# Second PSUM bank for the probability transposes of the last batch item in the attention phase, with the PE filler matmuls moved to another bank

A Trainium2 kernel in raw Bass, reviewed for correctness before it was run.

## The reference

~~~python
import numpy as np
import jax
import jax.numpy as jnp
def _softmax(x, axis=-1):
    return jax.nn.softmax(x, axis=axis)
def _gelu(x):
    return jax.nn.gelu(x, approximate=True)
def _silu(x):
    return jax.nn.silu(x)
def _sigmoid(x):
    return jax.nn.sigmoid(x)
def _layernorm(x, axis=-1, eps=1e-05):
    m = jnp.mean(x, axis=axis, keepdims=True)
    v = jnp.var(x, axis=axis, keepdims=True)
    return (x - m) / jnp.sqrt(v + eps)
def _scatter_add(tgt, idx, src, axis=0):
    return tgt.at[idx].add(src)
def _segment_sum(src, seg, n):
    return jax.ops.segment_sum(src, seg, n)
kernel_name = 'mk_flamingo_gated_d2_seqx_r4_b09ec0'
def setup_inputs(seed: int=0):
    np.random.seed(seed)
    _w = jnp.asarray
    def _rec_inputs():
        import jax
        import jax.numpy as jnp
        _rk = jax.random.key(seed)
        x = -0.0005146 + 1 * jax.random.normal(jax.random.fold_in(_rk, 1), (32, 256, 256), jnp.float32)
        _lenS = 256 - jax.random.randint(jax.random.fold_in(_rk, 7), (32,), 0, max(1, 256 // 4) + 1, jnp.int32)
        _lenS2 = 120 - jax.random.randint(jax.random.fold_in(_rk, 8), (32,), 0, max(1, 120 // 4) + 1, jnp.int32)
        _ctx_1024P = jax.random.normal(jax.random.fold_in(_rk, 11), (32, 16, 256), jnp.float32)
        _ctx_1024c = jax.random.dirichlet(jax.random.fold_in(_rk, 511), 0.3 * jnp.ones((16,), jnp.float32), (32, 120))
        _ctx_1024t = jnp.einsum('bsk,bkd->bsd', _ctx_1024c, _ctx_1024P)
        _ctx_1024t = _ctx_1024t * jax.lax.rsqrt(jnp.mean(jnp.square(_ctx_1024t)) + 1e-12) * 0.953939
        ctx_1024 = -0.000125008 + 0.999885 * (_ctx_1024t + 0.3 * jax.random.normal(jax.random.fold_in(_rk, 611), (32, 120, 256), jnp.float32))
        _validS = jnp.arange(256)[None, :] < _lenS[:, None]
        _validS2 = jnp.arange(120)[None, :] < _lenS2[:, None]
        _causal = jnp.tril(jnp.ones((256, 256), dtype=bool))
        mask_BxS2_bf1 = jnp.ones((32, 120), dtype=bool)
        _g = jax.random.normal(jax.random.fold_in(_rk, 9001), (2, 2), jnp.float32)
        _g = jnp.sign(_g) * jnp.maximum(jnp.abs(_g), 1.0) + (_g == 0) * 1.0
        g_xattn = _g[0]
        g_ffn = _g[1]
        return (x, ctx_1024, mask_BxS2_bf1, g_xattn, g_ffn)
    x, ctx_1024, mask_BxS2_bf1, g_xattn, g_ffn = _rec_inputs()
    def _L0_xattn_setup():
        import jax, jax.numpy as jnp
        import numpy as np
        H, DH = (8, 64)
        EPS = 1e-05
        def _ln(x, g, b):
            m = x.mean(-1, keepdims=True)
            v = ((x - m) ** 2).mean(-1, keepdims=True)
            return (x - m) / jnp.sqrt(v + EPS) * g + b
        key = jax.random.key(seed)
        ks = jax.random.split(key, 5)
        B, N, L, D = (4, 2048, 128, 256)
        inner = H * DH
        return {'x': jax.random.normal(ks[0], (B, N, D), jnp.float32), 'latents': jax.random.normal(ks[1], (B, L, D), jnp.float32), 'mask': jnp.ones((B, N), dtype=bool), 'g_x': jnp.ones((D,), jnp.float32), 'b_x': jnp.zeros((D,), jnp.float32), 'g_l': jnp.ones((D,), jnp.float32), 'b_l': jnp.zeros((D,), jnp.float32), 'w_q': jax.random.normal(ks[2], (D, inner), jnp.float32) * D ** (-0.5), 'w_kv': jax.random.normal(ks[3], (D, 2 * inner), jnp.float32) * D ** (-0.5), 'w_out': jax.random.normal(ks[4], (inner, D), jnp.float32) * inner ** (-0.5), 'g_o': jnp.ones((D,), jnp.float32), 'b_o': jnp.zeros((D,), jnp.float32)}
    _L0_xattn_all = _L0_xattn_setup()
    _L0_xattn_in = {k: v for k, v in _L0_xattn_all.items() if k in ('g_x', 'b_x', 'g_l', 'b_l', 'w_q', 'w_kv', 'w_out', 'g_o', 'b_o')}
    del _L0_xattn_all
    def _L0_ffn_setup():
        import jax, jax.numpy as jnp
        import numpy as np
        E = 8
        K = 2
        CAPACITY_FACTOR = 1.25
        key = jax.random.key(seed)
        ks = jax.random.split(key, 4)
        B, T, C, H = (8, 512, 256, 1024)
        x = jax.random.normal(ks[0], (B, T, C), jnp.float32)
        Wr = jax.random.normal(ks[1], (C, E), jnp.float32) * 0.02
        br = jnp.zeros((E,), jnp.float32)
        W1 = jax.random.normal(ks[2], (E, C, H), jnp.float32) * 0.02
        b1 = jnp.zeros((E, H), jnp.float32)
        W2 = jax.random.normal(ks[3], (E, H, C), jnp.float32) * 0.02
        b2 = jnp.zeros((E, C), jnp.float32)
        return {'x': x, 'Wr': Wr, 'br': br, 'W1': W1, 'b1': b1, 'W2': W2, 'b2': b2}
    _L0_ffn_all = _L0_ffn_setup()
    _L0_ffn_in = {k: v for k, v in _L0_ffn_all.items() if k in ('Wr', 'br', 'W1', 'b1', 'W2', 'b2')}
    del _L0_ffn_all
    def _L1_xattn_setup():
        import jax, jax.numpy as jnp
        import numpy as np
        DIM = 256
        NUM_HEADS = 16
        HEAD_DIM = DIM // NUM_HEADS
        B, L = (4, 1024)
        def _heads(x):
            Bb, Ll, _ = x.shape
            return x.reshape(Bb, Ll, NUM_HEADS, HEAD_DIM).transpose(0, 2, 1, 3)
        key = jax.random.key(seed)
        ks = jax.random.split(key, 11)
        s = 1.0 / np.sqrt(DIM)
        inp = {'q_seq': jax.random.normal(ks[0], (B, L, DIM), jnp.float32), 'k_seq': jax.random.normal(ks[1], (B, L, DIM), jnp.float32), 'v_seq': jax.random.normal(ks[2], (B, L, DIM), jnp.float32), 'Wq': jax.random.normal(ks[3], (DIM, DIM), jnp.float32) * s, 'bq': jax.random.normal(ks[4], (DIM,), jnp.float32) * s, 'Wk': jax.random.normal(ks[5], (DIM, DIM), jnp.float32) * s, 'bk': jax.random.normal(ks[6], (DIM,), jnp.float32) * s, 'Wv': jax.random.normal(ks[7], (DIM, DIM), jnp.float32) * s, 'bv': jax.random.normal(ks[8], (DIM,), jnp.float32) * s, 'Wo': jax.random.normal(ks[9], (DIM, DIM), jnp.float32) * s, 'bo': jax.random.normal(ks[10], (DIM,), jnp.float32) * s, 'extract_common': 1}
        return inp
    _L1_xattn_all = _L1_xattn_setup()
    _L1_xattn_in = {k: v for k, v in _L1_xattn_all.items() if k in ('Wq', 'bq', 'Wk', 'bk', 'Wv', 'bv', 'Wo', 'bo')}
    del _L1_xattn_all
    def _L1_ffn_setup():
        import jax, jax.numpy as jnp
        import numpy as np
        from jax import lax
        H = 256
        E = 8
        E_MLP = E - 4
        TOP_K = 2
        I = 128
        KC = 4
        SHARED_SCALE = 1.0
        key = jax.random.key(seed)
        ks = jax.random.split(key, 8)
        B, S = (4, 1024)
        s_h = 1.0 / np.sqrt(H)
        s_i = 1.0 / np.sqrt(I)
        return {'hidden_states': jax.random.normal(ks[0], (B, S, H), dtype=jnp.float32), 'Wr': jax.random.normal(ks[1], (H, E), dtype=jnp.float32) * s_h, 'router_bias': jnp.zeros((E,), dtype=jnp.float32), 'Wg': jax.random.normal(ks[2], (E_MLP, H, I), dtype=jnp.float32) * s_h, 'Wu': jax.random.normal(ks[3], (E_MLP, H, I), dtype=jnp.float32) * s_h, 'Wd': jax.random.normal(ks[4], (E_MLP, I, H), dtype=jnp.float32) * s_i, 'conv_w': jax.random.normal(ks[5], (KC, 1, H), dtype=jnp.float32) * (1.0 / np.sqrt(KC)), 'conv_b': jnp.zeros((H,), dtype=jnp.float32)}
    _L1_ffn_all = _L1_ffn_setup()
    _L1_ffn_in = {k: v for k, v in _L1_ffn_all.items() if k in ('Wr', 'router_bias', 'Wg', 'Wu', 'Wd', 'conv_w', 'conv_b')}
    del _L1_ffn_all
    return {'x': x, 'ctx_1024': ctx_1024, 'mask_BxS2_bf1': mask_BxS2_bf1, 'g_xattn': g_xattn, 'g_ffn': g_ffn, 'L0_xattn_g_x': _L0_xattn_in['g_x'], 'L0_xattn_b_x': _L0_xattn_in['b_x'], 'L0_xattn_g_l': _L0_xattn_in['g_l'], 'L0_xattn_b_l': _L0_xattn_in['b_l'], 'L0_xattn_w_q': _L0_xattn_in['w_q'], 'L0_xattn_w_kv': _L0_xattn_in['w_kv'], 'L0_xattn_w_out': _L0_xattn_in['w_out'], 'L0_xattn_g_o': _L0_xattn_in['g_o'], 'L0_xattn_b_o': _L0_xattn_in['b_o'], 'L0_ffn_Wr': _L0_ffn_in['Wr'], 'L0_ffn_br': _L0_ffn_in['br'], 'L0_ffn_W1': _L0_ffn_in['W1'], 'L0_ffn_b1': _L0_ffn_in['b1'], 'L0_ffn_W2': _L0_ffn_in['W2'], 'L0_ffn_b2': _L0_ffn_in['b2'], 'L1_xattn_Wq': _L1_xattn_in['Wq'], 'L1_xattn_bq': _L1_xattn_in['bq'], 'L1_xattn_Wk': _L1_xattn_in['Wk'], 'L1_xattn_bk': _L1_xattn_in['bk'], 'L1_xattn_Wv': _L1_xattn_in['Wv'], 'L1_xattn_bv': _L1_xattn_in['bv'], 'L1_xattn_Wo': _L1_xattn_in['Wo'], 'L1_xattn_bo': _L1_xattn_in['bo'], 'L1_ffn_Wr': _L1_ffn_in['Wr'], 'L1_ffn_router_bias': _L1_ffn_in['router_bias'], 'L1_ffn_Wg': _L1_ffn_in['Wg'], 'L1_ffn_Wu': _L1_ffn_in['Wu'], 'L1_ffn_Wd': _L1_ffn_in['Wd'], 'L1_ffn_conv_w': _L1_ffn_in['conv_w'], 'L1_ffn_conv_b': _L1_ffn_in['conv_b']}
def reference(x, ctx_1024, mask_BxS2_bf1, g_xattn, g_ffn, L0_xattn_g_x, L0_xattn_b_x, L0_xattn_g_l, L0_xattn_b_l, L0_xattn_w_q, L0_xattn_w_kv, L0_xattn_w_out, L0_xattn_g_o, L0_xattn_b_o, L0_ffn_Wr, L0_ffn_br, L0_ffn_W1, L0_ffn_b1, L0_ffn_W2, L0_ffn_b2, L1_xattn_Wq, L1_xattn_bq, L1_xattn_Wk, L1_xattn_bk, L1_xattn_Wv, L1_xattn_bv, L1_xattn_Wo, L1_xattn_bo, L1_ffn_Wr, L1_ffn_router_bias, L1_ffn_Wg, L1_ffn_Wu, L1_ffn_Wd, L1_ffn_conv_w, L1_ffn_conv_b):
    import jax
    import jax.numpy as jnp
    def _L0_xattn_ref(x, latents, mask, g_x, b_x, g_l, b_l, w_q, w_kv, w_out, g_o, b_o):
        import jax, jax.numpy as jnp
        import numpy as np
        H, DH = (8, 64)
        EPS = 1e-05
        def _ln(x, g, b):
            m = x.mean(-1, keepdims=True)
            v = ((x - m) ** 2).mean(-1, keepdims=True)
            return (x - m) / jnp.sqrt(v + EPS) * g + b
        B, Lq = (latents.shape[0], latents.shape[1])
        scale = DH ** (-0.5)
        xn = _ln(x, g_x, b_x)
        ln = _ln(latents, g_l, b_l)
        q = ln @ w_q
        kv_in = jnp.concatenate([xn, ln], axis=1)
        k, v = jnp.split(kv_in @ w_kv, 2, axis=-1)
        split = lambda t: t.reshape(t.shape[0], t.shape[1], H, DH).transpose(0, 2, 1, 3)
        q, k, v = (split(q) * scale, split(k), split(v))
        sim = jnp.einsum('bhid,bhjd->bhij', q, k)
        m = jnp.concatenate([mask, jnp.ones((B, Lq), dtype=bool)], axis=1)[:, None, None, :]
        sim = jnp.where(m, sim, -jnp.finfo(sim.dtype).max)
        attn = jax.nn.softmax(sim, axis=-1)
        out = jnp.einsum('bhij,bhjd->bhid', attn, v)
        out = out.transpose(0, 2, 1, 3).reshape(B, Lq, H * DH)
        return _ln(out @ w_out, g_o, b_o)
    def _L0_ffn_ref(x, Wr, br, W1, b1, W2, b2):
        import jax, jax.numpy as jnp
        import numpy as np
        E = 8
        K = 2
        CAPACITY_FACTOR = 1.25
        B, T, C = x.shape
        cap = max(1, int(T / E * CAPACITY_FACTOR))
        probs = jax.nn.softmax(x @ Wr + br, axis=-1)
        topk_p, topk_e = jax.lax.top_k(probs, K)
        e_flat = topk_e.reshape(B, T * K)
        p_flat = topk_p.reshape(B, T * K)
        oh = jax.nn.one_hot(e_flat, E, dtype=jnp.int32)
        pos_all = jnp.cumsum(oh, axis=1) - oh
        pos = jnp.take_along_axis(pos_all, e_flat[:, :, None], axis=2)[:, :, 0]
        keep = pos < cap
        b_idx = jnp.arange(B)[:, None]
        flat_idx = (e_flat * B + b_idx) * cap + jnp.minimum(pos, cap - 1)
        x_rep = jnp.broadcast_to(x[:, :, None, :], (B, T, K, C)).reshape(B, T * K, C)
        buf = jnp.zeros((E * B * cap, C), x.dtype).at[flat_idx.reshape(-1)].add((x_rep * keep[:, :, None].astype(x.dtype)).reshape(-1, C))
        buf = buf.reshape(E, B * cap, C)
        h = jax.nn.relu(jnp.einsum('enc,ech->enh', buf, W1) + b1[:, None, :])
        y = jnp.einsum('enh,ehc->enc', h, W2) + b2[:, None, :]
        y_tok = y.reshape(E * B * cap, C)[flat_idx.reshape(-1)].reshape(B, T * K, C)
        y_tok = y_tok * (p_flat * keep.astype(x.dtype))[:, :, None]
        return y_tok.reshape(B, T, K, C).sum(axis=2)
    def _L1_xattn_ref(q_seq, k_seq, v_seq, Wq, bq, Wk, bk, Wv, bv, Wo, bo, extract_common):
        import jax, jax.numpy as jnp
        import numpy as np
        DIM = 256
        NUM_HEADS = 16
        HEAD_DIM = DIM // NUM_HEADS
        B, L = (4, 1024)
        def _heads(x):
            Bb, Ll, _ = x.shape
            return x.reshape(Bb, Ll, NUM_HEADS, HEAD_DIM).transpose(0, 2, 1, 3)
        Q = _heads(q_seq @ Wq.T + bq)
        K = _heads(k_seq @ Wk.T + bk)
        V = _heads(v_seq @ Wv.T + bv)
        K_probs = jax.nn.softmax(K, axis=2)
        context = jnp.einsum('bhld,bhle->bhde', K_probs, V)
        attended = jnp.einsum('bhld,bhde->bhle', Q, context)
        if extract_common:
            target = attended
        else:
            target = V - attended
        Bb, _, Ll, _ = target.shape
        target = target.transpose(0, 2, 1, 3).reshape(Bb, Ll, DIM)
        return target @ Wo.T + bo
    def _L1_ffn_ref(hidden_states, Wr, router_bias, Wg, Wu, Wd, conv_w, conv_b):
        import jax, jax.numpy as jnp
        import numpy as np
        from jax import lax
        H = 256
        E = 8
        E_MLP = E - 4
        TOP_K = 2
        I = 128
        KC = 4
        SHARED_SCALE = 1.0
        B, S, Hd = hidden_states.shape
        T = B * S
        x = hidden_states.reshape(T, Hd)
        scores = jax.nn.sigmoid(x @ Wr)
        _, idx = lax.top_k(scores + router_bias, TOP_K)
        w = jnp.take_along_axis(scores, idx, axis=-1)
        w = w / (jnp.sum(w, axis=-1, keepdims=True) + 1e-09)
        cw = jnp.zeros((T, E), dtype=x.dtype).at[jnp.arange(T)[:, None], idx].add(w)
        g = jnp.einsum('th,ehi->tei', x, Wg)
        u = jnp.einsum('th,ehi->tei', x, Wu)
        hid = jax.nn.silu(g) * u
        mlp_out = jnp.einsum('tei,eih->teh', hid, Wd)
        routed = jnp.einsum('te,teh->th', cw[:, :E_MLP], mlp_out)
        routed = routed + cw[:, E_MLP:E_MLP + 1] * x
        routed = routed + cw[:, E_MLP + 2:E_MLP + 3] * x
        routed = routed + cw[:, E_MLP + 3:E_MLP + 4] * jax.nn.relu(x)
        routed = routed.reshape(B, S, Hd)
        shared = lax.conv_general_dilated(hidden_states, conv_w, window_strides=(1,), padding=[(KC - 1, 0)], dimension_numbers=('NHC', 'HIO', 'NHC'), feature_group_count=Hd) + conv_b
        return routed + SHARED_SCALE * shared
    x = x + jnp.tanh(g_xattn[0]) * _L0_xattn_ref(ctx_1024, _layernorm(x, axis=-1), mask_BxS2_bf1, L0_xattn_g_x, L0_xattn_b_x, L0_xattn_g_l, L0_xattn_b_l, L0_xattn_w_q, L0_xattn_w_kv, L0_xattn_w_out, L0_xattn_g_o, L0_xattn_b_o)
    x = x + jnp.tanh(g_ffn[0]) * _L0_ffn_ref(_layernorm(x, axis=-1), L0_ffn_Wr, L0_ffn_br, L0_ffn_W1, L0_ffn_b1, L0_ffn_W2, L0_ffn_b2)
    x = x + jnp.tanh(g_xattn[1]) * _L1_xattn_ref(_layernorm(x, axis=-1), ctx_1024, ctx_1024, L1_xattn_Wq, L1_xattn_bq, L1_xattn_Wk, L1_xattn_bk, L1_xattn_Wv, L1_xattn_bv, L1_xattn_Wo, L1_xattn_bo, 1)
    x = x + jnp.tanh(g_ffn[1]) * _L1_ffn_ref(_layernorm(x, axis=-1), L1_ffn_Wr, L1_ffn_router_bias, L1_ffn_Wg, L1_ffn_Wu, L1_ffn_Wd, L1_ffn_conv_w, L1_ffn_conv_b)
    return x
_drawn_inputs = setup_inputs
def setup_inputs(seed=0):
    import zlib
    import numpy as np
    out = dict(_drawn_inputs(seed))
    spreads = {'g_ffn': (-1.0, 0.2),
     'L0_xattn_g_x': (1.0, 0.2),
     'L0_xattn_b_x': (0.0, 0.1),
     'L0_xattn_g_l': (1.0, 0.2),
     'L0_xattn_b_l': (0.0, 0.1),
     'L0_xattn_g_o': (1.0, 0.2),
     'L0_xattn_b_o': (0.0, 0.1),
     'L0_ffn_br': (0.0, 0.328),
     'L0_ffn_b1': (0.0, 0.746),
     'L0_ffn_b2': (0.0, 0.448),
     'L1_ffn_router_bias': (0.0, 0.1),
     'L1_ffn_conv_b': (0.0, 0.1)}
    factors = {'L0_ffn_W1': 2.961, 'L1_xattn_bk': 8.0}
    for name, (base, spread) in spreads.items():
        noise = np.random.default_rng([zlib.crc32(name.encode()), seed]).standard_normal(out[name].shape)
        drawn = base * np.exp(spread * noise) if base else spread * noise
        out[name] = jnp.asarray(drawn.astype(out[name].dtype))
    for name, factor in factors.items():
        out[name] = (out[name] * factor).astype(out[name].dtype)
    return out
~~~

## The kernel before

This version passed the check below.

Parts that the change does not touch are left out, as marked.

~~~python
from contextlib import ExitStack
import numpy as np
import concourse.bass as bass
from concourse import mybir
F32 = mybir.dt.float32
F32R = mybir.dt.float32r
BF16 = mybir.dt.bfloat16
U8 = mybir.dt.uint8
U16 = mybir.dt.uint16
U32 = mybir.dt.uint32
ALU = mybir.AluOpType
ACT = mybir.ActivationFunctionType
AX = mybir.AxisListType
B, S, D = 32, 256, 256
C = 120
P = 128
KD = D // P
QT = S // P
H0, DH = 8, 64
INNER = H0 * DH
KI = INNER // P
NKV = C + S
EPS = 1e-5
E0, CAP = 8, max(1, int(S / 8 * 1.25))
SLOTS = B * CAP
HID = 1024
KH = HID // P
HD1 = 16
E1, EM = 8, 4
KC = 4
MASKED = 1e30
NOWHERE = 1 << 20
PASSES = ((0, 0), (0, 1), (1, 0))
# ... lines 34 to 46 left out
def split_product(nc, out, stationary, moving, tiles, start=True, stop=True):
# ... lines 48 to 51 left out
    return last
def keep_busy(nc, bank, stationary, moving, times):
    for _ in range(times):
        nc.tensor.matmul(bank, stationary, moving, start=True, stop=True)
# ... lines 56 to 65 left out
N_SOFT = 14
N_ROUTE = 11
def routing(nc, t, keep, ctx):
    def sb(name, shape, dt=F32):
        return ctx.enter_context(nc.sbuf_tensor("r_" + name, shape, dt))
    def sem(name):
        return ctx.enter_context(nc.semaphore("r_" + name))
# ... lines 73 to 169 left out
    def out_norm(eng, b, p):
        eng.wait_ge(rs1_ok, b + 1)
        eng.wait_ge(xb_ok, b + 1)
        at_least(eng, x1_out[p], 16 * (b // 2))
        eng.wait_ge(y1_ok, QT * (b + 1))
        for k in range(QT):
            nc.vector.scalar_tensor_tensor(x1[:, p, k], y1[:, k], rs1[:, k:k + 1], xb[:, k],
# ... lines 177 to 256 left out
    def router_turn(eng, b, p):
        eng.wait_ge(x2h_ok, QT * (b + 1))
        if isinstance(b, int) and b == B - 1:
            eng.wait_ge(route, N_ROUTE * (b - 1) + 1)
        else:
            eng.wait_ge(att_lo, KI * (b + 1) + 2)
        for k in range(KD):
            for i in range(QT):
                last = nc.tensor.transpose(values[:, k * S + i * P:k * S + (i + 1) * P],
                                           x2h[:, p, i, k * P:(k + 1) * P], ident[:])
        last.then_inc(rT_ok, 1)
    def router_logits(eng, b):
# ... lines 269 to 271 left out
        for i in range(QT):
            for k in range(KD):
                last = nc.tensor.matmul(values[:, i * E0:(i + 1) * E0], rT[:, k, i * P:(i + 1) * P],
                                        wr[:, k], start=k == 0, stop=k == KD - 1)
        last.then_inc(logit_ok, 1)
    def router_count(eng, b):
# ... lines 278 to 280 left out
        for i in range(QT):
            for k in range(i + 1):
                last = nc.tensor.matmul(values[:, i * E0:(i + 1) * E0], tri[:, 0 if k == i else 1],
                                        ohs[:, k], start=k == 0, stop=k == i)
        last.then_inc(count_ok, 1)
    keep["routing"] = {
        "ident": ident, "values": values, "tri": tri, "iota_e": iota_e, "slot0": slot0, "br": br, "wr": wr,
        "tgate": tgate, "minus_half": minus_half, "y1": y1, "xb": xb, "x1": x1, "mv1": mv1,
        "small_in": small_in, "att_lo": att_lo, "mv1_ok": mv1_ok, "y1_ok": y1_ok, "xb_ok": xb_ok, "x1_ok": x1_ok,
        "x1_out": x1_out, "soft": soft, "route": route, "x2h_ok": x2h_ok, "logit_ok": logit_ok,
        "store": store, "rsqrt": rsqrt, "norm1": norm1, "norm2": norm2, "dispatch": dispatch,
# ... lines 292 to 296 left out
def attend(nc, t, keep):
    ctx = ExitStack()
    with ctx:
        def sb(name, shape, dt=F32):
            return ctx.enter_context(nc.sbuf_tensor(name, shape, dt))
        def pb(name, shape):
            return ctx.enter_context(nc.psum_tensor(name, shape, F32))
        sems = []
        def sem(name):
            sems.append(ctx.enter_context(nc.semaphore(name)))
            return sems[-1]
        r = keep["routing"]
        ident, values, tri, iota_e, slot0, br, wr, tgate, minus_half, y1, xb, x1, mv1 = (r[n] for n in (
            "ident", "values", "tri", "iota_e", "slot0", "br", "wr", "tgate", "minus_half", "y1", "xb", "x1", "mv1"))
        small_in, att_lo, mv1_ok, y1_ok, xb_ok, x1_ok, x1_out, soft, route, x2h_ok, logit_ok = (r[n] for n in (
            "small_in", "att_lo", "mv1_ok", "y1_ok", "xb_ok", "x1_ok", "x1_out", "soft", "route", "x2h_ok", "logit_ok"))
        sent = keep["sent"]
        store, rsqrt, norm1, norm2, dispatch = (r[n] for n in ("store", "rsqrt", "norm1", "norm2", "dispatch"))
# ... lines 315 to 345 left out
        rden = sb("a_rden", [P, 4, 2])
        prob = sb("a_prob", [P, 4, 2, NKV])
        probT = sb("a_probT", [P, 2, 2, 3, S])
        att2 = sb("a_att2", [P, 2, KI, S], F32R)
        zeros = sb("a_zeros", [P, QT * D])
        stage_q = prob[:].rearrange("p s a n -> p (s a n)")[:, 0:KD * INNER].rearrange("p (k n) -> p k n", k=KD)
        stage_o = x1[:].rearrange("p a k d -> p (a k) d")
        stats1 = sb("a_stats1", [P, QT, 6])
        score = [pb(f"a_score{i}", [P, 512]) for i in range(4)]
        turned = pb("a_turned", [P, 512])
        work = [pb(f"a_work{i}", [P, 512]) for i in range(2)]
        SCORE_AT = tuple((u % 2 * 2, u % 2 * 2 + 1) for u in range(8))
        w_in = [sem(f"a_w_in{i}") for i in range(4)]
# ... lines 359 to 361 left out
        const_g = sem("a_const_g")
        waited = sem("a_waited")
        gate_ok = sem("a_gate_ok")
        zero_ok = sem("a_zero_ok")
        zeroed = sem("a_zeroed")
        xn_in = [sem(f"a_xn_in{i}") for i in range(2)]
        cn_in = [sem(f"a_cn_in{i}") for i in range(2)]
        xr_in = [sem(f"a_xr_in{i}") for i in range(2)]
        stats_ok, mv_ok, var_ok, rs_ok, xh_ok = (sem("a_" + s) for s in
                                                 ("stats_ok", "mv_ok", "var_ok", "rs_ok", "xh_ok"))
        xT_ok, cT_ok, kvx_ok, kvc_ok = (sem("a_" + s) for s in ("xT_ok", "cT_ok", "kvx_ok", "kvc_ok"))
        kvin_hi, kvin_lo = sem("a_kvin_hi"), sem("a_kvin_lo")
        k_made, k_hi, q_made, q_hi, v_made, v_ok = (sem("a_" + s) for s in (
            "k_made", "k_hi", "q_made", "q_hi", "v_made", "v_ok"))
        mrow_ok, rden_ok = sem("a_mrow_ok"), sem("a_rden_ok")
        score_ok, nmax_ok, exp_ok, norm_ok, turned_ok, prob_ok = (
            [sem(f"a_{s}{a}") for a in range(2)] for s in ("score_ok", "nmax_ok", "exp_ok", "norm_ok", "turned_ok",
                                                "prob_ok"))
        pv_made, att_hi = (sem("a_" + s) for s in ("pv_made", "att_hi"))
        out_ok, stats1_ok = (sem("a_" + s) for s in ("out_ok", "stats1_ok"))
        NG = 2 * KI
        VALUE_ROWS = ((0, C, C + P), (1, C + P, NKV), (2, 0, C))
        N_CLEAR = E0 * SLOTS // (P * 10)
        LAST = 3
        turned_keys = turned[:, 0:3 * P].rearrange("p (j q) -> p j q", j=3)
        def live(b, last=B):
            return not isinstance(b, int) or 0 <= b < last
        def here(b):
            return live(b, B - 1)
        def routed(b):
            return live(b, B - 2)
        ctx.callback(zero_semaphores, nc, sems)
        block = ctx.enter_context(nc.Block())
        def all_steps(eng, step):
            for s in range(B + LAST):
                step(s, s % 2)
        @block.sync
        def _(eng):
            def load(b, p):
                at_least(eng, xh_ok, 3 * (b - 1))
                eng.dma_start(xn[:, p], t["x"][bass.ds(b, 1)].rearrange("o (k p) d -> p (o k) d", p=P)) \
                    .then_inc(xn_in[p], 16)
                if not (isinstance(b, int) and b == 0):
                    eng.dma_start(cn[0:C, p], t["ctx"][bass.ds(b, 1)].rearrange("o c d -> c (o d)")) \
                        .then_inc(cn_in[p], 16)
            load(0, 0)
            eng.dma_start(stage_q, t["w_q"].rearrange("(k p) n -> p k n", p=P)).then_inc(w_in[0], 16)
            for n in range(2):
                eng.dma_start(stage_kv[:, :, n * INNER:(n + 1) * INNER],
# ... lines 411 to 510 left out
        def _(eng):
            eng.dma_start(cn[0:C, 0], t["ctx"][0]).then_inc(cn_in[0], 16)
            eng.dma_start(ident[:], t["ident"]).then_inc(first_in, 16)
            for i, name in enumerate(("g_l", "b_l", "g_x", "b_x")):
                eng.dma_start(aff[:, i], t[name]).then_inc(first_in, 16)
            eng.wait_ge(w_in[0], 16)
            nc.scalar.activation(wq[:, 0], stage_q, ACT.Copy).then_inc(w_high, 1)
            eng.wait_ge(w_in[1], 16)
            nc.scalar.activation(wkv[:, 0, :, 0:INNER], stage_kv[:, :, 0:INNER], ACT.Copy).then_inc(w_high, 1)
            eng.wait_ge(first_in, 16 * N_FIRST)
            def standardise(b, p):
# ... lines 522 to 529 left out
            def affine_x(b):
                eng.wait_ge(xT_ok, b + 1)
                at_least(eng, kvin_lo, 2 * b - 1)
                for k in range(KD):
                    nc.scalar.activation(kvin[:, k, C:NKV], work[0][:, k * S:(k + 1) * S], ACT.Identity,
                                         bias=aff[:, 1, k:k + 1], scale=aff[:, 0, k:k + 1]).then_inc(kvx_ok, 1)
            def affine_c(b):
# ... lines 537 to 541 left out
            def kvin_high(b, p, part):
                lo, hi, made = ((C, NKV, kvx_ok), (0, C, kvc_ok))[part]
                eng.wait_ge(made, KD * (b + 1))
                at_least(eng, k_made, KI * (b - 1))
                at_least(eng, q_made, 2 * (b - 1))
                at_least(eng, v_made, 3 * (b - 1))
                nc.scalar.activation(kvin2[:, p, 0, :, lo:hi], kvin[:, :, lo:hi], ACT.Copy).then_inc(kvin_hi, 1)
            def k_high(b, p, m):
                eng.wait_ge(k_made, KI * b + m + 1)
                for a in range(2):
                    at_least(eng, score_ok[a], NG * (b - 1))
                nc.scalar.activation(kT[:, p, m], work[0][:, 0:NKV], ACT.Copy).then_inc(k_hi, 1)
            def q_high(b, p, i):
                eng.wait_ge(q_made, 2 * b + 2 - i)
                for a in range(2):
                    at_least(eng, score_ok[a], NG * (b - 1))
                nc.scalar.activation(qT[:, p, 2 * i:2 * i + 2], work[1][:].rearrange("p (m s) -> p m s", m=2),
                                     ACT.Copy, scale=DH ** -0.5).then_inc(q_hi, 1)
            def v_out(b, p, j):
                eng.wait_ge(v_made, 3 * b + 3 - j)
                at_least(eng, pv_made, KI * (b - 1))
                rows = C if j == 2 else P
                nc.scalar.activation(vo[0:rows, p, j].rearrange("p m a d -> p (m a d)"),
                                     work[0 if j == 0 else 1][0:rows], ACT.Copy).then_inc(v_ok, 1)
            def exps(b, u, a):
                eng.wait_ge(nmax_ok[a], NG * b + u + 1)
                nc.scalar.activation(prob[:, u % 4, a], prob[:, u % 4, a], ACT.Exp,
                                     bias=nmax[:, u % 4, a:a + 1], scale=-1.0,
                                     accum_out=den[:, u % 4, a:a + 1]).then_inc(exp_ok[a], 1)
            def turned_out(b, u, a):
                eng.wait_ge(turned_ok[a], NG * b + u + 1)
                at_least(eng, pv_made, KI * b + u // 2 - 1)
                nc.scalar.activation(probT[:, u // 2 % 2, a, :, u % 2 * P:(u % 2 + 1) * P], turned_keys, ACT.Copy) \
                    .then_inc(prob_ok[a], 1)
            def att_high(b, m):
                eng.wait_ge(pv_made, KI * b + m + 1)
                at_least(eng, out_ok, b)
                nc.scalar.activation(att2[:, 0, m], values[:, 0:S], ACT.Copy).then_inc(att_hi, 1)
            def w1_higher(n):
                eng.wait_ge(keep["w1_loaded"], 16 * KD)
                nc.scalar.activation(keep["w1"][:, 0, n], stage_kv[:, n], ACT.Copy).then_inc(keep["w_high"], 1)
            def step(s, p):
                q = 1 - p
                if isinstance(s, int) and s == 2:
                    eng.wait_ge(small_in, 16 * N_SMALL)
                    nc.scalar.activation(tgate[:], gate[:], ACT.Tanh).then_inc(gate_ok, 1)
                if isinstance(s, int) and s == 3:
                    eng.wait_ge(w_in[3], 16)
                    nc.scalar.activation(wo[:, 0], stage_o, ACT.Copy).then_inc(w_high, 1)
                if live(s - 2):
                    k_high(s - 2, p, 3)
                if live(s - 3):
                    att_high(s - 3, 3)
                if live(s - 2):
                    v_out(s - 2, p, 1)
                    turned_out(s - 2, 1, 0)
                if live(s - 1):
# ... lines 599 to 617 left out
                if isinstance(s, int) and s == 0:
                    eng.wait_ge(w_in[2], 16)
                    nc.scalar.activation(wkv[:, 0, :, INNER:], stage_kv[:, :, INNER:], ACT.Copy).then_inc(w_high, 1)
                if live(s - 2):
                    turned_out(s - 2, 4, 0)
# ... lines 623 to 670 left out
        def _(eng):
# ... lines 672 to 682 left out
            def kvin_low(b, p, part):
                lo, hi = ((C, NKV), (0, C))[part]
                eng.wait_ge(kvin_hi, 2 * b + part + 1)
                nc.vector.tensor_tensor(kvin2[:, p, 1, :, lo:hi], kvin[:, :, lo:hi],
                                        kvin2[:, p, 0, :, lo:hi].bitcast(F32), ALU.subtract).then_inc(kvin_lo, 1)
            def mask_line(b, p):
                if isinstance(b, int) and b == 0:
                    eng.wait_ge(mask_in, 16)
                for a in range(2):
                    at_least(eng, nmax_ok[a], NG * (b - 1))
                nc.vector.tensor_scalar(mask_row[:, p, 0:C], mask_u8[:, bass.ds(b, 1)].rearrange("p o c -> p (o c)"),
                                        -1.0, MASKED, ALU.add, ALU.mult).then_inc(mrow_ok, 1)
            def row_max(b, p, u, a):
                at_least(eng, turned_ok[a], NG * b + u - 3)
                if u == 0:
                    eng.wait_ge(mrow_ok, b + 1)
                eng.wait_ge(score_ok[a], NG * b + u + 1)
                by_itself(eng, waited)
                nc.vector.tensor_tensor_reduce(prob[:, u % 4, a], score[SCORE_AT[u][a]][:, 0:NKV], mask_row[:, p],
                                               -1.0, 3.0e38, ALU.add, ALU.min,
                                               nmax[:, u % 4, a:a + 1]).then_inc(nmax_ok[a], 1)
            def over_sum(b, u):
                for a in range(2):
                    eng.wait_ge(exp_ok[a], NG * b + u + 1)
                nc.vector.reciprocal(rden[:, u % 4], den[:, u % 4]).then_inc(rden_ok, 1)
            def normalise(b, u, a):
                eng.wait_ge(rden_ok, NG * b + u + 1)
                nc.vector.tensor_scalar(prob[:, u % 4, a], prob[:, u % 4, a], rden[:, u % 4, a:a + 1], None, ALU.mult) \
                    .then_inc(norm_ok[a], 1)
            def turned_out(b, u, a):
                eng.wait_ge(turned_ok[a], NG * b + u + 1)
                at_least(eng, pv_made, KI * b + u // 2 - 1)
                nc.vector.tensor_copy(probT[:, u // 2 % 2, a, :, u % 2 * P:(u % 2 + 1) * P], turned_keys) \
                    .then_inc(prob_ok[a], 1)
            def att_low(b, m):
                eng.wait_ge(att_hi, KI * b + m + 1)
                nc.vector.tensor_tensor(att2[:, 1, m], values[:, 0:S], att2[:, 0, m].bitcast(F32),
                                        ALU.subtract).then_inc(att_lo, 1)
            def out_stat(b):
                eng.wait_ge(out_ok, b + 1)
                for k in range(QT):
                    nc.vector.bn_stats(stats1[:, k], work[1][:, k * D:(k + 1) * D]).then_inc(stats1_ok, 1)
                eng.wait_ge(stats1_ok, QT * (b + 1))
                by_itself(eng, waited)
                for k in range(QT):
                    nc.vector.bn_aggr(mv1[:, k], stats1[:, k]).then_inc(mv1_ok, 1)
            def out_centre(b):
                eng.wait_ge(mv1_ok, QT * (b + 1))
                for k in range(QT):
                    nc.vector.scalar_tensor_tensor(y1[:, k], work[1][:, k * D:(k + 1) * D], mv1[:, k, 0:1], go[:],
                                                   ALU.subtract, ALU.mult).then_inc(y1_ok, 1)
            def w1_lower(n):
                eng.wait_ge(keep["w_high"], n + 1)
                nc.vector.tensor_tensor(keep["w1"][:, 1, n], stage_kv[:, n], keep["w1"][:, 0, n].bitcast(F32),
                                        ALU.subtract).then_inc(keep["w_low"], 1)
            def weights_lower(n, both, whole):
                eng.wait_ge(w_high, n + 1)
                nc.vector.tensor_tensor(both[:, 1], whole, both[:, 0].bitcast(F32), ALU.subtract) \
                    .then_inc(w_low, 1)
            nc.vector.memset(turned[:], 0.0).then_inc(const_ok, 1)
            nc.vector.memset(mask_row[:, :, C:NKV], 0.0).then_inc(const_ok, 1)
            def step(s, p):
# ... lines 745 to 863 left out
            all_steps(eng, step)
        @block.tensor
        def _(eng):
            def turn_x(b):
                eng.wait_ge(xh_ok, 3 * (b + 1))
                at_least(eng, k_hi, KI * (b - 1) + 3)
                for k in range(KD):
                    for i in range(QT):
                        last = nc.tensor.transpose(work[0][:, k * S + i * P:k * S + (i + 1) * P],
                                                   xh[:, i, k * P:(k + 1) * P], ident[:])
                last.then_inc(xT_ok, 1)
            def turn_c(b):
                eng.wait_ge(xh_ok, 3 * (b + 1))
                at_least(eng, att_lo, KI * (b - 2) + 3)
                for k in range(KD):
                    last = nc.tensor.transpose(values[:, k * C:(k + 1) * C],
                                               xh[0:C, 2, k * P:(k + 1) * P], ident[0:C, 0:C])
                last.then_inc(cT_ok, 1)
            def project_k(b, p, m):
                if m == 0:
                    eng.wait_ge(kvin_lo, 2 * (b + 1))
                    at_least(eng, v_ok, 3 * b)
                elif m == 3:
                    eng.wait_ge(k_hi, KI * b + 3)
                    if not (isinstance(b, int) and b >= B - 1):
                        eng.wait_ge(kvx_ok, KD * (b + 2))
                else:
                    eng.wait_ge(k_hi, KI * b + m)
                cols = slice(m * P, (m + 1) * P)
                split_product(nc, work[0][:, 0:NKV], lambda a, k: wkv[:, a, k, cols],
                              lambda a, k: kvin2[:, p, a, k, :], KD).then_inc(k_made, 1)
            def project_q(b, p, i):
                if i == 1:
                    eng.wait_ge(kvin_lo, 2 * (b + 1) - 1)
                    at_least(eng, y1_ok, QT * (b - 1))
                    at_least(eng, v_ok, 3 * b - 1)
                else:
                    eng.wait_ge(q_hi, 2 * b + 1)
                for m in range(2):
                    cols = slice((2 * i + m) * P, (2 * i + m + 1) * P)
                    last = split_product(nc, work[1][:, m * S:(m + 1) * S], lambda a, k: wq[:, a, k, cols],
                                         lambda a, k: kvin2[:, p, a, k, C:NKV], KD)
                last.then_inc(q_made, 1)
            def project_v(b, p, j):
                if j == 2:
                    eng.wait_ge(q_hi, 2 * b + 2)
                    eng.wait_ge(kvin_lo, 2 * (b + 1))
                elif j == 1:
                    eng.wait_ge(v_ok, 3 * b + 1)
                else:
                    eng.wait_ge(k_hi, KI * b + 4)
                if isinstance(b, int) and b == 0:
                    eng.wait_ge(w_low, 3)
                _, lo, hi = VALUE_ROWS[j]
                split_product(nc, work[0 if j == 0 else 1][0:hi - lo, :], lambda a, k: kvin2[:, p, a, k, lo:hi],
                              lambda a, k: wkv[:, a, k, INNER:], KD).then_inc(v_made, 1)
            def scores(b, p, u):
                m, i = u // 2, u % 2
                if i == 0:
                    eng.wait_ge(k_hi, KI * b + m + 1)
                    eng.wait_ge(q_hi, 2 * (b + 1))
                for a in range(2):
                    at_least(eng, nmax_ok[a], NG * b + u - 1)
                for a in range(2):
                    rows = slice(64 * a, 64 * a + 64)
                    nc.tensor.matmul(score[SCORE_AT[u][a]][:, 0:NKV], qT[rows, p, m, i * P:(i + 1) * P],
                                     kT[rows, p, m], start=True, stop=True).then_inc(score_ok[a], 1)
            BUSY = {(3, 1): 7, (4, 0): 18, (4, 1): 2, (5, 0): 5, (5, 1): 2, (6, 1): 4, (7, 0): 4, (7, 1): 4}
            def turn_prob(b, u, a):
                if b == B - 1 and (u, a) in BUSY:
                    eng.wait_ge(v_ok, 3 * B)
                    keep_busy(nc, work[0][:, 0:P], ident[:], ident[:], BUSY[u, a])
                eng.wait_ge(norm_ok[a], NG * b + u + 1)
                at_least(eng, prob_ok[1 - a], NG * b + u + a)
                for j, lo, hi in VALUE_ROWS:
                    last = nc.tensor.transpose(turned[0:hi - lo, j * P:(j + 1) * P], prob[:, u % 4, a, lo:hi],
                                               ident[:])
                last.then_inc(turned_ok[a], 1)
            def times_v(b, p, m):
                for a in range(2):
                    eng.wait_ge(prob_ok[a], NG * b + 2 * m + 2)
                if m == 0:
                    eng.wait_ge(v_ok, 3 * (b + 1))
                    at_least(eng, route, N_ROUTE * (b - 2) + 1)
                    if isinstance(b, int) and b == 0:
                        eng.wait_ge(kvc_ok, KD * 2)
                    if isinstance(b, int) and b == 1:
                        eng.wait_ge(att_lo, KI)
                elif m == 1:
                    eng.wait_ge(att_lo, KI * b + 1)
                elif m == 2:
                    eng.wait_ge(att_lo, KI * b + 2)
                    at_least(eng, soft, N_SOFT * (b - 1) + 1)
                else:
                    eng.wait_ge(att_lo, KI * b + 3)
                    if not (isinstance(b, int) and b >= B - 2):
                        eng.wait_ge(kvc_ok, KD * (b + 3))
                for j, lo, hi in VALUE_ROWS:
                    for a in range(2):
                        last = nc.tensor.matmul(values[64 * a:64 * a + 64, 0:S], vo[0:hi - lo, p, j, m, a],
                                                probT[0:hi - lo, m % 2, a, j], start=j == 0, stop=j == 2)
                last.then_inc(pv_made, 1)
            def output(b):
                if isinstance(b, int) and b == 0:
                    eng.wait_ge(w_low, 4)
                if isinstance(b, int) and b == B - 1:
                    eng.wait_ge(y1_ok, QT * b)
                else:
                    eng.wait_ge(v_ok, 3 * b + 5)
                eng.wait_ge(att_lo, KI * b + 3)
                for i in range(QT):
                    for k in range(KI):
                        if i == 0 and k == KI - 1:
                            eng.wait_ge(att_lo, KI * (b + 1))
                        last = split_product(nc, work[1][:, i * D:(i + 1) * D],
                                             lambda a, _: att2[:, a, k, i * P:(i + 1) * P],
                                             lambda a, _: wo[:, a, k], 1, start=k == 0, stop=k == KI - 1)
                last.then_inc(out_ok, 1)
            def step(s, p):
                q = 1 - p
                if s == 0:
                    eng.wait_ge(zero_ok, 1)
                    keep_busy(nc, score[3][:], zeros[:, 0:P], zeros[:], 8)
                    eng.wait_ge(first_in, 16 * N_FIRST)
                if s == 1:
                    keep_busy(nc, score[3][:], zeros[:, 0:P], zeros[:], 2)
                    eng.wait_ge(w_low, 2)
                    eng.wait_ge(const_ok, 1)
# ... lines 992 to 1063 left out
            all_steps(eng, step)
            keep_busy(nc, work[0][:, 0:P], ident[:], ident[:], 8)
N_FIRST = 5
N_SMALL = 9
N_CONST = 5
CH = 2 * P
NC = SLOTS // CH
PIECES = 4
FIRST_ROWS_DONE = (E0 - 1) * NC + 1
LATE = (("WqT", KD * D), ("WkT", KD * D), ("WvT", KD * D), ("WoT", KD * D),
        ("Wg", EM * KD * P), ("Wu", EM * KD * P), ("Wd", EM * D), ("Wr1", KD * E1))
LATE_AT = {name: sum(size for _, size in LATE[:n]) for n, (name, _) in enumerate(LATE)}
LATE_SIZE = sum(size for _, size in LATE)
SPLIT_SIZE = 2 * EM * KD * P
def experts(nc, t, keep):
    ctx = ExitStack()
    with ctx:
        def sb(name, shape, dt=F32):
            return ctx.enter_context(nc.sbuf_tensor(name, shape, dt))
        def pb(name, shape):
            return ctx.enter_context(nc.psum_tensor(name, shape, F32))
        sems = []
        def sem(name):
            sems.append(ctx.enter_context(nc.semaphore(name)))
            return sems[-1]
        w1_in = keep["w1_in"]
        w2_in = keep["w2_in"]
        w1 = [keep["w1"], sb("e_w1", [P, 2, KD, HID], F32R)]
        w2 = sb("e_w2", [P, 2, 2, KH, D], F32R)
        b1, b2, rows = keep["b1"], keep["b2"], keep["rows"]
        ident = keep["ident"]
        early, r = keep["early"], keep["routing"]
        rowsT = sb("e_rowsT", [P, 2, 2, KD, CH], F32R)
        hidden = sb("e_hidden", [P, KH, CH])
        hidden2 = sb("e_hidden2", [P, 2, 2, KH, CH], F32R)
        y = sb("e_y", [P, 2, 2, D])
        turned = pb("e_turned", [P, KD * CH])
        first = pb("e_first", [P, 4, 512])
        second = [pb(f"e_second{i}", [P, 2, D]) for i in range(2)]
# ... lines 1103 to 1112 left out
        def late_piece(n):
            cols = slice(n * SPLIT_SIZE // PIECES, (n + 1) * SPLIT_SIZE // PIECES)
            return late[:, LATE_AT["Wg"]:][:, cols], late2[:, 0, cols], late2[:, 1, cols]
        def piece(p, n, plane):
            if n < 2:
                return w1_in[:, n], w1[p][:, plane, n]
            half = slice((n - 2) * KH // 2, (n - 1) * KH // 2)
            return w2_in[:, half], w2[:, p, plane, half]
        def rounds(eng, step):
            def pair(e0, last):
                for p in range(2):
                    for c in range(NC):
                        step((e0 + p) * NC + c, e0 + p, p, c, (p * NC + c) % 2,
                             NC * (1 - p) + NC - 1 - c if last else NC)
            for e0 in range(0, E0, 2):
                pair(e0, e0 == E0 - 2)
# ... lines 1129 to 1131 left out
        def _(eng):
            def load_piece(e, n):
                at_least(eng, w_low, PIECES * (e - 1) + n + 1)
                if n < 2:
                    src = t["W1"][bass.ds(e, 1), n * P:(n + 1) * P].rearrange("o p h -> p (o h)")
                else:
                    rows_of = slice((n - 2) * HID // 2, (n - 1) * HID // 2)
                    src = t["W2"][bass.ds(e, 1), rows_of].rearrange("o (k p) d -> p (o k) d", p=P)
# ... lines 1140 to 1151 left out
            for name, size in LATE:
                dst = late[:, LATE_AT[name]:LATE_AT[name] + size]
                if name in ("Wg", "Wu"):
                    src = t[name].rearrange("e (k p) i -> p (e k) i", p=P)
                    dst = dst.rearrange("p (n i) -> p n i", i=P)
                elif name == "Wd":
                    src, dst = t[name].rearrange("e p d -> p e d"), dst.rearrange("p (e d) -> p e d", e=EM)
                else:
                    src = t[name].rearrange("(k p) d -> p k d", p=P)
                    dst = dst.rearrange("p (k d) -> p k d", k=KD)
# ... lines 1162 to 1192 left out
        def _(eng):
            def split(e, p, n):
                eng.wait_ge(w_in[n], 16 * (e + 1 if n >= KD else e))
                if n == 0:
                    at_least(eng, second_ok, NC * (e - 1))
                src, dst = piece(p, n, 0)
                nc.scalar.activation(dst, src, ACT.Copy).then_inc(w_high, 1)
            def rows_higher(g, q):
                eng.wait_ge(turned_ok, g + 1)
                at_least(eng, first_ok, 4 * (g - 1))
                nc.scalar.activation(rowsT[:, q, 0], turned[:], ACT.Copy).then_inc(rows_high, 1)
            def relu(g, e, j):
                eng.wait_ge(first_ok, 4 * g + j + 1)
# ... lines 1206 to 1221 left out
            def step(g, e, p, c, q, left):
# ... lines 1223 to 1231 left out
                elif c < PIECES:
                    eng.wait_ge(late_in, 16 * len(LATE))
                    nc.scalar.activation(late_piece(c)[1], late_piece(c)[0], ACT.Copy).then_inc(late_high, 1)
            rounds(eng, step)
        @block.vector
# ... lines 1237 to 1351 left out
N_SMALL_F = 9
def opening(nc, t, keep, ctx):
    def sb(name, shape, dt=F32):
        return ctx.enter_context(nc.sbuf_tensor("o_" + name, shape, dt))
    def sem(name):
        return ctx.enter_context(nc.semaphore("o_" + name))
# ... lines 1358 to 1452 left out
def finish(nc, t, keep):
    ctx = ExitStack()
    with ctx:
        def sb(name, shape, dt=F32):
            return ctx.enter_context(nc.sbuf_tensor(name, shape, dt))
        def pb(name, shape):
            return ctx.enter_context(nc.psum_tensor(name, shape, F32))
        sems = []
        def sem(name):
            sems.append(ctx.enter_context(nc.semaphore(name)))
# ... lines 1463 to 1536 left out
        N_ROUTE = 16
        N_OWN = 4
        N_CV = KD * (KC - 1)
        LAST = 5
# ... lines 1541 to 1636 left out
        def _(eng):
# ... lines 1638 to 1683 left out
            def keys_turned(b):
                eng.wait_ge(kT_made, b + 1)
                at_least(eng, cx_made, b)
                nc.scalar.activation(kp[:], bank_c[0:C, 0:D], ACT.Copy).then_inc(kp_ok, 1)
            def x4_padded(b):
                eng.wait_ge(x4T_low, b + 1)
# ... lines 1690 to 2040 left out
def build(nc, t):
    with ExitStack() as ctx:
        keep = {
            "weight": ctx.enter_context(nc.sbuf_tensor("keep_weight", [P, B, QT * 2], F32)),
            "row": ctx.enter_context(nc.sbuf_tensor("keep_row", [P, B, QT * 2], U32)),
            "gate": ctx.enter_context(nc.sbuf_tensor("keep_gate", [P, 4], F32)),
            "sent": [ctx.enter_context(nc.semaphore(f"sent{i}")) for i in range(2)],
            "picked_in": [ctx.enter_context(nc.semaphore(f"picked_in{i}")) for i in range(2)],
            "late_in": ctx.enter_context(nc.semaphore("late_in")),
            "late_high": ctx.enter_context(nc.semaphore("late_high")),
            "late_low": ctx.enter_context(nc.semaphore("late_low")),
        }
        keep["bank"] = ctx.enter_context(nc.psum_tensor("keep_bank", [P, 512], F32))
        keep["w2_in"] = ctx.enter_context(nc.sbuf_tensor("w2_in", [P, KH, D], F32))
        keep["ident"] = ctx.enter_context(nc.sbuf_tensor("keep_ident", [P, P], F32))
        keep["w1"] = ctx.enter_context(nc.sbuf_tensor("keep_w1", [P, 2, KD, HID], F32R))
        keep["b1"] = ctx.enter_context(nc.sbuf_tensor("keep_b1", [P, KH, E0], F32))
        keep["b2"] = ctx.enter_context(nc.sbuf_tensor("keep_b2", [P, E0, D], F32))
        keep["rows"] = ctx.enter_context(nc.sbuf_tensor("keep_rows", [P, 2, 2, D], F32))
        for name in ("w_high", "w_low", "biases_in"):
            keep[name] = ctx.enter_context(nc.semaphore("e_" + name))
        keep["rows_in"] = [ctx.enter_context(nc.semaphore(f"e_rows_in{i}")) for i in range(2)]
        keep["w2_loaded"] = [ctx.enter_context(nc.semaphore(f"e_w2_in{i}")) for i in range(2)]
        keep["w1_in"] = ctx.enter_context(nc.sbuf_tensor("w1_in", [P, KD, HID], F32))
        keep["w1_loaded"] = ctx.enter_context(nc.semaphore("w1_loaded"))
# ... lines 2066 to 2068 left out
        keep["late"] = ctx.enter_context(nc.sbuf_tensor("late", [P, LATE_SIZE], F32))
        keep["late2"] = ctx.enter_context(nc.sbuf_tensor("late2", [P, 2, SPLIT_SIZE], F32R))
        experts(nc, t, keep)
        finish(nc, t, keep)
def constants():
# ... lines 2074 to 2083 left out
    return {
        "ident": eye, "headrow": headrow, "firstrow": firstrow, "tri": tri, "heads1": heads1,
        "iota_e": np.tile(np.arange(E0, dtype=np.float32), (P, 1)),
        "slot0": np.tile(slot0.astype(np.float32), (P, 1, 1)),
    }
NAMES = {
# ... lines 2090 to 2099 left out
TURNED = {"WqT": "L1_xattn_Wq", "WkT": "L1_xattn_Wk", "WvT": "L1_xattn_Wv", "WoT": "L1_xattn_Wo"}
# ... lines 2101 to 2111 left out
def kernel(**inputs):
# ... lines 2113 to 2116 left out
    t = {n: nc.dram_tensor(n, a.shape, mybir.dt.from_np(a.dtype), kind="ExternalInput").ap()
         for n, a in arrays.items()}
    t["out"] = nc.dram_tensor("out", (B, S, D), F32, kind="ExternalOutput").ap()
    t["x1"] = nc.dram_tensor("x1", (B, S, D), F32, kind="Internal").ap()
    t["slots"] = nc.dram_tensor("slots", (E0 * SLOTS, D), F32, kind="Internal").ap()
    t["answers"] = nc.dram_tensor("answers", (E0 * SLOTS, D), F32, kind="Internal").ap()
# ... lines 2123 to 2126 left out
~~~

## The change

For the last batch item the projection bank `work[0]` is idle once its last value projection is copied out, so it can serve as a second landing bank for transposed probabilities. From `u = 2` on, the `a = 1` transposes go to `work[0]` and the `a = 0` ones stay in `turned`. Each transpose then waits only for its own bank's previous copy-out instead of the other head's copy. The filler matmuls that keep the PE busy move to `work[1]`, guarded by the count that shows the previous item's output projection has been consumed.

~~~diff
--- before.py
+++ after.py
@@ -382,9 +382,11 @@
         NG = 2 * KI
         VALUE_ROWS = ((0, C, C + P), (1, C + P, NKV), (2, 0, C))
         N_CLEAR = E0 * SLOTS // (P * 10)
         LAST = 3
-        turned_keys = turned[:, 0:3 * P].rearrange("p (j q) -> p j q", j=3)
+        def turned_keys(b, u, a):
+            bank = work[0] if b == B - 1 and u > 1 and a == 1 else turned
+            return bank[:, 0:3 * P].rearrange("p (j q) -> p j q", j=3)
         def live(b, last=B):
             return not isinstance(b, int) or 0 <= b < last
         def here(b):
             return live(b, B - 1)
@@ -570,9 +572,9 @@
                                      accum_out=den[:, u % 4, a:a + 1]).then_inc(exp_ok[a], 1)
             def turned_out(b, u, a):
                 eng.wait_ge(turned_ok[a], NG * b + u + 1)
                 at_least(eng, pv_made, KI * b + u // 2 - 1)
-                nc.scalar.activation(probT[:, u // 2 % 2, a, :, u % 2 * P:(u % 2 + 1) * P], turned_keys, ACT.Copy) \
+                nc.scalar.activation(probT[:, u // 2 % 2, a, :, u % 2 * P:(u % 2 + 1) * P], turned_keys(b, u, a), ACT.Copy) \
                     .then_inc(prob_ok[a], 1)
             def att_high(b, m):
                 eng.wait_ge(pv_made, KI * b + m + 1)
                 at_least(eng, out_ok, b)
@@ -711,9 +713,9 @@
                     .then_inc(norm_ok[a], 1)
             def turned_out(b, u, a):
                 eng.wait_ge(turned_ok[a], NG * b + u + 1)
                 at_least(eng, pv_made, KI * b + u // 2 - 1)
-                nc.vector.tensor_copy(probT[:, u // 2 % 2, a, :, u % 2 * P:(u % 2 + 1) * P], turned_keys) \
+                nc.vector.tensor_copy(probT[:, u // 2 % 2, a, :, u % 2 * P:(u % 2 + 1) * P], turned_keys(b, u, a)) \
                     .then_inc(prob_ok[a], 1)
             def att_low(b, m):
                 eng.wait_ge(att_hi, KI * b + m + 1)
                 nc.vector.tensor_tensor(att2[:, 1, m], values[:, 0:S], att2[:, 0, m].bitcast(F32),
@@ -930,14 +932,19 @@
                                      kT[rows, p, m], start=True, stop=True).then_inc(score_ok[a], 1)
             BUSY = {(3, 1): 7, (4, 0): 18, (4, 1): 2, (5, 0): 5, (5, 1): 2, (6, 1): 4, (7, 0): 4, (7, 1): 4}
             def turn_prob(b, u, a):
                 if b == B - 1 and (u, a) in BUSY:
+                    eng.wait_ge(y1_ok, QT * b)
+                    keep_busy(nc, work[1][:, 0:P], ident[:], ident[:], BUSY[u, a])
+                eng.wait_ge(norm_ok[a], NG * b + u + 1)
+                if b == B - 1 and u == 2 and a == 1:
                     eng.wait_ge(v_ok, 3 * B)
-                    keep_busy(nc, work[0][:, 0:P], ident[:], ident[:], BUSY[u, a])
-                eng.wait_ge(norm_ok[a], NG * b + u + 1)
-                at_least(eng, prob_ok[1 - a], NG * b + u + a)
+                elif b == B - 1 and u > 2:
+                    eng.wait_ge(prob_ok[a], NG * b + u)
+                else:
+                    at_least(eng, prob_ok[1 - a], NG * b + u + a)
                 for j, lo, hi in VALUE_ROWS:
-                    last = nc.tensor.transpose(turned[0:hi - lo, j * P:(j + 1) * P], prob[:, u % 4, a, lo:hi],
+                    last = nc.tensor.transpose(turned_keys(b, u, a)[0:hi - lo, j], prob[:, u % 4, a, lo:hi],
                                                ident[:])
                 last.then_inc(turned_ok[a], 1)
             def times_v(b, p, m):
                 for a in range(2):
~~~

## The check

The check is the build for the chip, then a run in the instruction-level simulator with its race detector on. The run must end, and the outputs must be finite and agree with the reference within bounds. The ways it can end:

A. it passes
B. a data race: two accesses to the same memory (SBUF, PSUM or DRAM) that nothing orders, a PSUM bank conflict among them
C. a semaphore race: a wait that different increments can meet, or an increment or clear that is not ordered with a wait and can change what the wait sees
D. deadlock or hang: instructions wait on each other for ever, whether the build finds the cycle, the simulator stops, or the run times out
E. NaN or inf turns up in an output or on the way
F. wrong values: finite, but they differ from the reference by more than the check allows
G. a read of memory that was never written or still holds another tile's data, or an access out of bounds
H. the build refuses the kernel: no space, an operand or instruction that the hardware rules do not allow, or a check of the builder such as low-precision accumulation
I. the chip stops the program with an error

## The review, before the run

Constants used: B = 32, so the special item is b = 31. NG = 8, so NG*b = 248. QT = 2 and KI = 4.

**`turned` bank, a = 0.**
- (2,0) takes the `else` branch and waits `prob_ok[1] >= 250`, so (1,1) has left `turned`.
- (3,0) waits `prob_ok[0] >= 251`, so (2,0) is out. Later `u` follow the same rule.
- From (2,1) on no `a = 1` transpose writes this bank, so the dropped cross wait is not needed.

**`work[0]`, a = 1.**
- Its earlier users for b = 31 are `turn_x`, `affine_x`, `project_k`, `project_v(j=0)`, `k_high` and `v_out(j=0)`.
- `project_v(j=0)` waits `k_hi` KI*b+4, and `v_out` runs j = 2, 1, 0. `v_ok >= 96` therefore means the last read of `work[0]` is done, and (2,1) waits for exactly that.
- `turn_x` has no item 32.
- (3,1) waits `prob_ok[1] >= 251`, so (2,1) is copied out. The chain continues to (7,1).
- The closing `keep_busy(nc, work[0][:, 0:P], ...)` follows `times_v(31, 3)`, which waits both `prob_ok` at 256. No reader is left.

**`work[1]`, filler.**
- `y1_ok >= 62` means both `out_centre` instructions of item 30 are done; `out_stat` precedes them through `mv1_ok`.
- `output(30)` already waited `v_ok >= 95`, so the j = 2 and j = 1 reads of item 31 precede it.
- `output(31)` is on the same in-order engine and opens with `start=True`, so filler data does not leak into it.

**Semaphore counts.** ScalarE and VectorE both have a `turned_out` that increments `prob_ok[a]`. Turn (u,a) waits for (u-1,a), directly or at u = 2 through the old chain, so the increments of each `a` stay totally ordered. `turned_ok[a]` comes from the PE only, and each a still has one increment per u.

**Reuse of `prob`, `den`, `rden` and `probT`.**
- `row_max` waits `turned_ok[a]` of the same `a`.
- `over_sum` waits both `exp_ok`.
- `turned_out` waits `pv_made`, and `times_v` waits both `prob_ok`.
- None of these leaned on the removed cross wait.

**Unwritten partitions.** The j = 2 block fills 120 rows, but the copy reads 128. `turned` was memset for that reason and `work[0]` was not. However, `project_v(j=0)` wrote 128 rows by all 512 columns of `work[0]`, so rows 120–127 hold finite old values. The PSUM page of the Trainium skill says a starting write clears bits and leaves data. `times_v` reads only `probT[0:hi - lo]`, so those rows never reach a result.

**Banks and shapes.** Reads of `turned` and writes of `work[0]` are in different banks. `turned_keys(b, u, a)[0:hi - lo, j]` is [rows, 128], the same region as the old slice. `turned_keys` selects the same bank for writer and reader from the same (b, u, a).

**Numerics.** The copied values and their precision are unchanged.

**Least trusted: the two stronger waits against program order.** The PE step body and most of the VectorE order are not shown.
1. `v_ok >= 96` moves from (3,1) to (2,1). It hangs if `project_v(31, 0)` is issued after turn (2,1), or if its `v_out` sits behind a copy that needs that turn. `times_v(31, 0)` needs the same count and naturally follows turn (2,0), which waits for its last input. That makes the earlier position likely.
2. `y1_ok >= 62` at (3,1) hangs if VectorE reaches `out_centre(30)` only after `turned_out(31, 3, 1)`, or after `row_max(31, 7, 1)`, which needs `turned_ok[1] >= 252`. In an ordinary step `output(s-3)` comes early, because `att_high(s-3, 3)` and `v_out(s-2, 1)` open the ScalarE step. `project_q(s-1, 1)` and the whole router chain before `times_v(s-2, 2)` also depend on `out_centre`. The filler table starts at (3,1), where real PE work seems to run out, so `output(30)` is probably already issued.

The other changed waits are weaker than the old chain and cannot create a cycle.

Chances: A 0.70, B 0.05, C 0.03, D 0.15, E 0.01, F 0.02, G 0.02, H 0.01, I 0.01.

Forecast: A

## The result

The version passed the check. It also gave the right result on a Trainium2 chip.

## An earlier try

An earlier version of this change failed with a data race:

~~~text
PsumBankConflict: PSUM bank conflict (core 0): DVE READ(a_work0) and the earlier PE WRITE(a_work0) both use PSUM bank 6, partitions 0-31, and nothing orders them: the earlier instruction is PE instruction #6184 and engine DVE is only synchronized with PE instructions through #6169. Two engines may not access one 2048-byte PSUM bank within the same 32-partition quadrant at the same time, reads included and whether or not their bytes overlap (here partitions 0-127 on PE and 0-127 on DVE): the bank is one single-ported RAM per partition and the hardware does not arbitrate. On trn2 the NEFF runs to completion and NRT reports TRAINIUM_NC_ERROR_TYPE_PSUM_COLLISION (NRT_EXEC_COMPLETED_WITH_ERR, code 1004), a colliding read can return corrupted data and a colliding Activation or DVE write is mostly dropped; measured for every pairing of a PE write, an Activation read or write and a DVE read or write in one block, clean across quadrants and across banks. Order the two with a semaphore wait, or put them on different banks. (neuron-cc's scheduler fences such pairs, in a pass concourse does not run; Tile serializes the accesses to each PSUM bank.)
[cut]
~~~

From that version to this one:

~~~diff
--- before.py
+++ after.py
@@ -927,20 +927,20 @@
                 for a in range(2):
                     at_least(eng, nmax_ok[a], NG * b + u - 1)
                 for a in range(2):
                     rows = slice(64 * a, 64 * a + 64)
                     nc.tensor.matmul(score[SCORE_AT[u][a]][:, 0:NKV], qT[rows, p, m, i * P:(i + 1) * P],
                                      kT[rows, p, m], start=True, stop=True).then_inc(score_ok[a], 1)
             BUSY = {(3, 1): 7, (4, 0): 18, (4, 1): 2, (5, 0): 5, (5, 1): 2, (6, 1): 4, (7, 0): 4, (7, 1): 4}
             def turn_prob(b, u, a):
                 if b == B - 1 and (u, a) in BUSY:
-                    eng.wait_ge(v_ok, 3 * B)
-                    keep_busy(nc, work[0][:, 0:P], ident[:], ident[:], BUSY[u, a])
+                    eng.wait_ge(y1_ok, QT * b)
+                    keep_busy(nc, work[1][:, 0:P], ident[:], ident[:], BUSY[u, a])
                 eng.wait_ge(norm_ok[a], NG * b + u + 1)
                 if b == B - 1 and u == 2 and a == 1:
                     eng.wait_ge(v_ok, 3 * B)
                 elif b == B - 1 and u > 2:
                     eng.wait_ge(prob_ok[a], NG * b + u)
                 else:
                     at_least(eng, prob_ok[1 - a], NG * b + u + a)
                 for j, lo, hi in VALUE_ROWS:
                     last = nc.tensor.transpose(turned_keys(b, u, a)[0:hi - lo, j], prob[:, u % 4, a, lo:hi],
~~~

## Which parts matter

Each of these was run through the same check:

- the change without its part at lines 386 to 386 (from `turned_keys = turned[:, 0:3 * P].rearrange("p (j q) -> p j q", j=3)`) of the kernel before: was refused by the build ("AssertionError: assertion failed: bass.cur_block.is_none() /   line 2128, in kernel: build(nc, t) /   line 2072, in build: attend(nc, t, keep)")
- the change without its part at lines 574 to 574 (from `nc.scalar.activation(probT[:, u // 2 % 2, a, :, u % 2 * P:(u % 2 + 1) `) of the kernel before: was refused by the build ("AssertionError: assertion failed: bass.cur_block.is_none() /   line 2130, in kernel: build(nc, t) /   line 2074, in build: attend(nc, t, keep)")
- the change without its part at lines 934 to 939 (from `eng.wait_ge(v_ok, 3 * B)`) of the kernel before: failed with a data race ("PsumBankConflict: PSUM bank conflict (core 0): DVE READ(a_work0) and the earlier PE WRITE(a_work0) both use PSUM bank 6, partitions 0-31, and nothing orders them: the earlier instruction is PE instruction #6184 and engine DVE is only synchronized with PE instructions through #6169. Two engines may not access one 2048-byte PSUM bank within the same 32-partition quadrant at the same time, reads included and whether or not their bytes overlap (here partitions 0-127 on PE and 0-127 on DVE): the bank is one single-ported RAM per partition and the hardware doe")

## Why

The run ended with correct outputs and no report from the race detector. The lines shown account for most of that. B = 32, so the special item is b = 31.

**Filler matmuls.** This is the place that broke before. The filler in `turn_prob` is issued before `norm_ok` and before either `prob_ok` wait, so those waits cannot protect the bank it writes.

In the earlier try the filler wrote `work[0][:, 0:P]` behind `eng.wait_ge(v_ok, 3 * B)`. That count frees `work[0]` from the value projection. It says nothing about the `a = 1` copy, which reads `work[0]` after `turned_ok[a]`. The tool's report fits this gap: a DVE read of `a_work0`, ordered only through PE #6169, against PE write #6184. The printed diff to this version changes only the filler's wait and bank, so that change removed the conflict.

The run without lines 934 to 939 brings back all of the old `turn_prob`: the filler on `work[0]`, the old cross wait, and the transposes of both heads into `turned`, while the `a = 1` copies from u = 2 on still read `work[0]`. It fails with the same conflict, but it does not test the cross wait by itself. By the code, the cross wait stands after the filler of its own turn, so it cannot protect that filler.

**`work[1]`.** `eng.wait_ge(y1_ok, QT * b)` is 62, which is two `out_centre` instructions for each of items 0 to 30.
- `out_centre(30)` needs `mv1_ok`, hence `out_stat(30)`, hence `out_ok` from `output(30)`.
- `output(30)` waited `v_ok` 3*30+5 = 95, so the j = 2 and j = 1 copies of item 31 had left `work[1]`.
- `output(31)` follows on the same engine and starts with `start=k == 0`.

By itself, a count one item smaller would not cover VectorE's reads of the output of item 30 (not run).

**`work[0]` as a landing bank.** Turn (2,1) waits `v_ok` 96. The j = 0 copy is the third of item 31, so it is out by then, and `project_v(31, 0)` had itself waited for the last `k_high`. From u = 3, `prob_ok[a] >= NG * b + u` means that (u-1, a) has been copied out. A value one lower would not cover that copy (not run).

**`prob_ok` order.** Two engines increment it, ScalarE `prob_ok[0]` and VectorE `prob_ok[1]`. Turn (2,1) has no `prob_ok` wait of its own. Turn (2,0) waits `prob_ok[1] >= 250`; the increments of each `a` come from one engine, so they stay in sequence.

**Rows 120 to 127.** The copy reads 128 rows of the j = 2 block, where the transpose writes 120. `project_v(31, 0)` had written 128 rows by 512 columns there. `times_v` uses only `probT[0:hi - lo]`.

**What is not settled.** The step bodies are left out, so the absence of a cycle rests on the run having ended. The `v_ok` wait at (2,1), the `prob_ok[a]` waits and the `y1_ok` wait were never removed one at a time. The runs without lines 386 and 574 stopped at a builder assertion. The likely reason is that without line 386 a slice is called like a function, and without line 574 a function is passed as an operand. They say nothing about ordering. No timing is shown.

## On a chip

The result states that this version also gave the right result on a Trainium2 chip, so nothing in its values is left open for that run. By the page "PSUM — Partial Sum Buffer" of the Trainium skill, a bank collision on the chip ends with status 1004 and can return wrong data; the simulator reports such a pair when nothing orders it. Whether the change saves time on the chip is not shown.

## The review in hindsight

The forecast was right. What decided it was following each bank separately: `v_ok >= 96` for `work[0]` and `y1_ok >= 62` for `work[1]`. The waits it trusted least, which move earlier in PE order, were a fair choice: the step bodies are left out, and only the run closes that point.

There is one real gap. The review shows that the filler is safe on `work[1]`, but never says why it could not stay on `work[0]`. The filler stands before the `norm_ok` and `prob_ok` waits, so on `work[0]` it could write under an `a = 1` copy still in flight. Both failing runs hit that hazard. Checking the old filler line against the new reader of `work[0]` would have shown it, and would have shown that the filler had to move or to wait for that copy.

## What to carry to other kernels

When an idle PSUM bank gets a new reader, list every other writer and reader of that bank, including filler matmuls whose results nobody uses. Unless something orders the two, a dummy write still conflicts with another engine's read of the same bank and quadrant, whether or not the bytes overlap. Check that the wait standing before each such write covers the new reader: a wait placed after the write, or one that counts only the bank's former user, does not.
